# A change to a kernel

A Trainium2 kernel in raw Bass. Each change is traced through the code before it is run; then its result is given, and at the end why.

## The inputs

From the reference program:

~~~python
kernel_name = 'mk_seq_postln_d1_jaxref_r4_83cfb6'
~~~

The reference program's inputs, by name, type and shape:

~~~text
L0_attn_x: float32 [2, 4096, 256]
L0_attn_WA: float32 [16, 256]
L0_attn_WB: float32 [16, 256]
L0_attn_WC: float32 [256, 16]
L0_attn_WD: float32 [256, 256]
L0_attn_bD: float32 [256]
L0_attn_Wg: float32 [256, 256]
L0_attn_bg: float32 [256]
L0_ffn_attention_mask: float32 [4, 1, 1024, 1024]
L0_ffn_position_ids: int32 [4, 1024]
L0_ffn_router_w: float32 [256, 1]
L0_ffn_router_b: float32 [1]
L0_ffn_wq: float32 [256, 256]
L0_ffn_wk: float32 [256, 256]
L0_ffn_wv: float32 [256, 256]
L0_ffn_wo: float32 [256, 256]
L0_ffn_w1: float32 [256, 1024]
L0_ffn_w2: float32 [1024, 256]
L0_ffn_ln1: float32 [256]
L0_ffn_ln2: float32 [256]
~~~

## The kernel

This version passes the check below. Parts that the changes do not touch are left out, as marked.

~~~python
from contextlib import ExitStack
import numpy as np
import concourse.bass as bass
from concourse import mybir
ALU = mybir.AluOpType
ACT = mybir.ActivationFunctionType
F32 = mybir.dt.float32
BF16 = mybir.dt.bfloat16
F32R = mybir.dt.float32r
I32 = mybir.dt.int32
X = mybir.AxisListType.X
P = 128
B, S, D = 2, 4096, 256
N = 16
F = 1024
H, HD = 16, 16
KD = D // P
# ... lines 18 to 21 left out
NT = NG * T
XBUF = 4
XS = 3
BROW = 64
HROWS = 3 * N
K = S // 8
MS = 1024
C = K // P
# ... lines 30 to 38 left out
VALS = 15
# ... lines 40 to 45 left out
HP = 32
# ... lines 47 to 49 left out
M_STORES = MS // P
# ... lines 51 to 73 left out
def build(nc, x_in, WA, WB, WC, WD, bD, Wg, bg, mask_in, pos_in, router_w, router_b,
          wq, wk, wv, wo, w1, w2, ln1, ln2, out):
    with ExitStack() as ctx:
        def sb(name, shape, dt=F32):
            return ctx.enter_context(nc.sbuf_tensor(name, shape, dt))
# ... lines 79 to 85 left out
        mt_dram = [nc.dram_tensor(f"mt_scratch{b}", (MS, K), F32, kind="Internal").ap() for b in range(B)]
        ps = ctx.enter_context(nc.psum_tensor("ps", [P, 8, 512], F32))
        ident = sb("ident", [P, P])
# ... lines 89 to 96 left out
        hn = sb("hn", [P, C, D])
        wab_hi, wab_lo = (sb(f"wab_{n}", [P, KD, 2 * BROW], F32R) for n in ("hi", "lo"))
# ... lines 99 to 142 left out
        slot_b = sb("slot_b", [P, B, 2, NT], BF16)
        at_lo = sb("at_lo", [P, B, C, NT], BF16)
        lo_vals = arena[:, 4096:4096 + B * C * VALS * NT // 2].bitcast(BF16).rearrange(
            "p (b c v n) -> p b c v n", b=B, c=C, v=VALS)
        geq = lo_vals.rearrange("p b c v n -> p b (c v) n")[:, :, 0:CAND, :]
        picked = sb("picked", [P, B, C, VALS])
        pick_f = sb("pick_f", [P, B, 2, C])
        wf_sel = sb("wf_sel", [P, B, C, 3])
# ... lines 151 to 162 left out
        x_sel = [sb(f"x_sel{b}", [P, C, D]) for b in range(B)]
        keep = ob_sb
        pos_tok = sb("pos_tok", [P, B, MS // P], I32)
        pos_last = sb("pos_last", [P, B, 1], I32)
        pos_f = sb("pos_f", [P, B, C])
        trig = [sb(f"trig{b}", [P, 8, C, HD // 2]) for b in range(B)]
        x_lo = under(*[(f"x_lo{j}", [P, KD, GT], F32R) for j in range(XS)])
        big = sb("big", [P, C * MS])
        wraw = big[:, 3 * KD * GT:3 * KD * GT + 4 * D].rearrange("p (m h d) -> p m h d", m=2, h=2)
        m_rows = [m[:, 0:C * MS].rearrange("p (c s) -> p c s", c=C) for m in (big, arena)]
        m_k = [arena2[:, 2048:4096].rearrange("p (c k) -> p c k", c=C), nmask[1]]
        prT = [big[:, n * 2048:(n + 1) * 2048].rearrange("p (h c n) -> p h c n", h=HG, c=C) for n in range(2)]
        hidden_sb = big[:, :].rearrange("p (f n) -> p f n", f=FB)
        m_turned = [[early[n // 4][:, n % 4 * K:(n % 4 + 1) * K] for n in range(MS // P)],
                    [big[:, n * K:(n + 1) * K] for n in range(MS // P)]]
        ms = [sb(f"ms{b}", [P, 6, C]) for b in range(B)]
# ... lines 179 to 187 stand in the diff
        kx = scratch(992, B * 2 * NT, I32).rearrange("p (b k n) -> p b k n", b=B, k=2)
        kb = scratch(1120, B * BYTES * NT, I32).rearrange("p (b k n) -> p b k n", b=B, k=BYTES)
        key = scratch(1376, B * BYTES * NT // 2, BF16).rearrange("p (b k n) -> p b k n", b=B, k=BYTES)
        left = scratch(1504, B * NT // 2, BF16).rearrange("p (b n) -> p b n", b=B)
        w_rest = scratch(1536, B * 3 * NT).rearrange("p (b k n) -> p b k n", b=B, k=3)
# ... lines 193 to 199 stand in the diff
        qkT = [arena[:, 4096 * m:4096 * (m + 1)].bitcast(BF16)[0:ER, 0:H * K].rearrange("r (h n) -> r h n", h=H)
               for m in range(2)]
        at_hi = arena2[:, 0:B * P * NT // 2].bitcast(BF16).rearrange("p (b h n) -> p b h n", b=B, h=P)
        v_odd = sb("v_odd", [P, C * HG * HP])
        v_cur = [v.rearrange("p (c h w) -> p c h w", c=C, h=HG) for v in (arena2[:, 8704:9216], v_odd[:, :])]
        sm = [arena2[:, n * K:(n + 1) * K] for n in range(4)]
        pr = [arena2[:, 2048 + n * K:2048 + (n + 1) * K] for n in range(4)]
        oT = arena2[:, 8192:8704]
        nmax = sb("nmax", [P, C, HG])
        rinv = sb("rinv", [P, C, HG])
        rsum = sb("rsum", [P, C, HG])
        rinv_w = arena2[:, 4096:4608].rearrange("p (c h w) -> p c h w", c=C, h=HG)
# ... lines 212 to 226 left out
        at_ready = sems("at_ready")
        lo_ready = sems("lo_ready")
        rows_picked = sems("rows_picked")
        rest_picked = sems("rest_picked")
        rows_ready = sems("rows_ready")
        x_sel_in = [sems(f"x_sel_in{b}_", C) for b in range(B)]
# ... lines 233 to 240 left out
        mT_ready = sems("mT_ready")
# ... lines 242 to 247 left out
        hn_ready = sems("hn_ready")
        hnT1_done = sems("hnT1_done")
        hnT1_ready = sems("hnT1_ready")
# ... lines 251 to 254 left out
        qk_ready = sems("qk_ready")
        v_ready = sems("v_ready")
        angle_ready = sems("angle_ready")
# ... lines 258 to 300 left out
        rec_done = sem("rec_done")
        g_ready = sem("g_ready")
        u_ready = sem("u_ready")
        t_ready = sem("t_ready")
        s_ready = sem("s_ready")
        var_ready = sem("var_ready")
        rq_ready = sem("rq_ready")
        nb_ready = sem("nb_ready")
        ob_ready = sem("ob_ready")
        r2_ready = sem("r2_ready")
        dve_step = sem("dve_step")
        out_stored = sems("out_stored")
# ... lines 313 to 319 stand in the diff
        units = [(c, h) for c in range(C) for h in range(HG)]
        def hg_is(hg, n):
            return isinstance(hg, int) and hg == n
        def first(b, hg):
            return b == 0 and hg_is(hg, 0)
        def unit_number(b, hg, u):
            return (hg + b * TURNS) * UNITS + u
        def second_out(b, c):
            return ps[:, O_BANKS[c], 0:D] if b == B - 1 else ps[:, 6 + c // 2, (c % 2) * D:(c % 2 + 1) * D]
        def all_turns(body):
            for hg in range(TURNS):
                body(hg)
        def pair_number(b, hg):
            return hg // 2 + b * PAIRS
        def copy_probs(eng, copy, b, hg, u):
# ... lines 335 to 338 left out
            copy(prT[c % 2][:, h, :, :], ps[:, 2 + u % 2, :].rearrange("p (k n) -> p k n", k=C)
# ... lines 340 to 342 left out
        def _(sp):
# ... lines 344 to 348 left out
            sp.dma_start(rw_row[:, :], router_w.rearrange("d a -> a d").broadcast_to((P, D))).then_inc(router_loaded, 16)
            sp.dma_start(rb_col[:, :], router_b.rearrange("(a d) -> a d", a=1).broadcast_to((P, 1))).then_inc(router_loaded, 16)
# ... lines 351 to 359 left out
            for r in range(2):
                for h in range(HG):
                    at = h * HP + r * HD
                    sp.dma_start(wo_pair[at:at + HD, :, :], wo_v[r][h]).then_inc(w2_loaded, 16)
# ... lines 364 to 370 left out
            for b in range(B):
                for n in range(MS // P):
                    sp.wait_ge(mT_ready[b], n + 1)
                    sp.dma_start(mt_dram[b][n * P:(n + 1) * P, :], m_turned[b][n]).then_inc(mT_stored[b], 16)
# ... lines 375 to 378 left out
        def _(pool):
            pool.memset(bias_row[:, :], 0.0).then_inc(bias_zeroed, 1)
            pool.memset(ident[:, :], 0.0).then_inc(ident_ready, 1)
            pool.wait_ge(ident_ready, 1)
            pool.affine_select(out=ident[:, :], in_=ident[:, :], compare_op=ALU.not_equal, fill=1.0, base=0,
# ... lines 384 to 405 left out
            pool.iota(hi_rep[:, :, :], [[1, P], [0, NT]], base=0, channel_multiplier=0,
# ... lines 407 to 409 left out
            for b in range(B):
                pool.iota(vals[:, b, 0, :], [[0, NT]], base=0, channel_multiplier=1,
                          allow_small_or_imprecise_dtypes=True).then_inc(pool_const, 1)
                pool.iota(vals[:, b, 1, :], [[1, NT]], base=0, channel_multiplier=0,
# ... lines 414 to 416 left out
            def total(G, q):
# ... lines 418 to 420 left out
                elif G == 0:
# ... lines 422 to 441 left out
            def positions():
                pool.wait_ge(pos_loaded, 16 * 2 * B)
                steps_p.done(pool.tensor_copy(pos_val[:, :, 0:MS // P], pos_tok[:, :, :]))
                steps_p.link(pool.tensor_copy(pos_val[:, :, MS // P:NT], pos_last[:, :, :].broadcast_to((P, B, NT - MS // P))))
                for k in range(3):
                    steps_p.link(pool.tensor_copy(vals[:, :, POS + k, :], pos_val[:, :, :]))
                    if k < 2:
                        steps_p.link(pool.tensor_tensor(pos_val[:, :, :], pos_val[:, :, :], vals[:, :, POS + k, :], ALU.subtract))
            def factors(b):
# ... lines 451 to 453 left out
                pool.tensor_tensor(Wf[:, b, 1:3, :], r2[:, :, b, :], vr[:, b:b + 1, :].broadcast_to((P, 2, NT)),
                                   ALU.mult).then_inc(factors_ready[b], 1)
                pool.wait_ge(factors_ready[b], 1)
            def split_values(b):
# ... lines 458 to 460 left out
                for k in range(3):
                    v = vals[:, b, 2 + 3 * k:5 + 3 * k, :]
# ... lines 463 to 485 left out
                if G == NG + 1:
                    factors(0)
                if G == NG + 2:
                    split_values(0)
                if G + 1 < NGB:
                    rest_of_h(G + 1)
            factors(1)
            split_values(1)
            def gather(dst, table, index, signal):
                pool.indirect_dma_start(out=dst, out_offset=None, in_=table,
                                        in_offset=bass.IndirectOffsetOnAxis(ap=index, axis=0)).then_inc(signal, 16)
            def rsqrt(dst, src, ready, n, signal):
# ... lines 498 to 504 stand in the diff
                for c in range(C):
                    gather(x_sel[b][:, c, :], out_flat, row_x[:, b, c:c + 1], x_sel_in[b][c])
            def gather_mask_rows(b):
# ... lines 508 to 528 stand in the diff
                    pool.memset(arena2[:, 2048:4096].rearrange("p (n k) -> p n k", n=4)[:, :, K - 1:K],
                                0.0).then_inc(zeroed, 1)
                    pool.wait_ge(zeroed, 3)
                pool.wait_ge(v_ready[b], C)
                def turn_body(hg):
                    turn = hg + b * TURNS
                    if turn >= 2:
                        pool.wait_ge(pv_done, (turn - 1) * C)
                    half = hg % 2 * HD
                    pool.tensor_copy(v_cur[hg % 2][:, :, :, half:half + HD], v_sb[b][:, :, bass.ts(hg, HG * HD)].rearrange(
                        "p c (h w) -> p c h w", h=HG)).then_inc(v_cur_ready, 1)
                turn_body(0)
                if b == 0:
# ... lines 542 to 546 left out
            for b in range(B):
                for part, cs in enumerate(PARTS[b]):
# ... lines 549 to 551 left out
                    for c in cs:
                        n = P - (c == C - 1)
                        pool.wait_ge(fin_ready[b], c + 1)
                        pool.indirect_dma_start(out=out_flat,
                                                out_offset=bass.IndirectOffsetOnAxis(ap=row_x[0:n, b, c:c + 1], axis=0),
                                                in_=x_sel[b][0:n, c, :], in_offset=None).then_inc(scattered, 16)
        @block.tensor
        def _(pe):
            def transposes(G, c):
# ... lines 561 to 563 left out
                elif c == 1:
                    pe.wait_ge(x_lo_ready[0], G + 1)
                for t in range(T):
                    mm = pe.transpose(ps[:, 0, t * P:(t + 1) * P],
                                      x_sb[G % XBUF][:, t, c * P:(c + 1) * P], ident[:, :])
# ... lines 569 to 580 left out
            def gates(G, q):
# ... lines 582 to 584 left out
                for t in range(2):
                    tt = 2 * q + t
                    for c in range(KD):
                        hi, lo = (x[G % XS][:, c, tt * P:(tt + 1) * P] for x in (x_hi, x_lo))
                        o = ps[:, 3 + 2 * q + t, :]
                        pe.matmul(o, hi, wgd_hi[:, c, :], start=(c == 0), stop=False)
                        pe.matmul(o, hi, wgd_lo[:, c, :], start=False, stop=False)
# ... lines 592 to 611 left out
            for c in range(KD):
                for m in range(2):
                    pe.transpose(ps[:, 2, (c * 2 + m) * N:(c * 2 + m + 1) * N],
                                 wab_raw[:, m, c * P:(c + 1) * P], ident[0:N, 0:N])
            for h in range(2):
                mm = pe.transpose(ps[0:HROWS, 5, h * P:(h + 1) * P], wc_raw[:, h, :], ident[:, :])
            mm.then_inc(wt_done, 1)
            transposes(0, 1)
            for c in range(KD):
                for m in range(2):
                    for h in range(2):
                        mm = pe.transpose(ps[:, 3 + c, m * D + h * P:m * D + (h + 1) * P],
                                          wraw[:, m, h, c * P:(c + 1) * P], ident[:, :])
# ... lines 625 to 639 left out
                if G + 1 < NGB:
                    recurrence_inputs(G + 1)
                gates(G, 1)
            def count(b, r):
                pe.wait_ge(geq_ready[b], r + 1)
                for n in range(NT // 4):
                    mm = pe.matmul(ps[:, R_BANK[b], CNT:CNT + 4 * CAND], ones_b[:, :], geq[:, b, :, 4 * n:4 * n + 4],
                                   start=(n == 0), stop=(n == NT // 4 - 1))
                mm.then_inc(cnt_sum[b], 1)
            def flag_sums(b):
                pe.wait_ge(flags_ready[b], 1)
                pe.matmul(ps[:, R_BANK[b], BEL:BEL + 2 * NT], below_b[:, :], flags[:, b, :, :], start=True, stop=True)
# ... lines 652 to 658 stand in the diff
                                   start=(n == 0), stop=(n == NT - 1))
                mm.then_inc(signal[b], 1)
# ... lines 661 to 666 stand in the diff
            for r in range(4, ROUNDS):
                count(1, r - 4)
                count(0, r)
            count(1, 4)
            flag_sums(0)
            count(1, 5)
            count(1, 6)
            pick_rows(0)
# ... lines 675 to 692 stand in the diff
                for c in range(C):
                    pe.wait_ge(qk_ready[1], 3 + c // 2)
                    pe.wait_ge(v_ready[1], 3 + c // 2)
                    for k in range(C):
                        mm = pe.transpose(ps[:, M_BANKS[c], k * P:(k + 1) * P], m_k[0][:, k, c * P:(c + 1) * P], ident[:, :])
                    mm.then_inc(nm_done[0], 1)
            def turn_second_mask_columns():
                pe.wait_ge(m_k_in[1], 16 * C)
                for c in range(C):
                    for k in range(C):
# ... lines 703 to 720 stand in the diff
                pe.wait_ge(w_ready, KD)
                for c in chunks:
                    pe.wait_ge(hnT1_ready[b], c + 1)
                    if c >= 2:
                        pe.wait_ge(qk_ready[b], c - 1)
                        pe.wait_ge(v_ready[b], c - 1)
                    elif b > 0:
                        pe.wait_ge(qk_ready[b - 1], c + C - 1)
                        pe.wait_ge(v_ready[b - 1], c + C - 1)
                    for k in range(KD):
                        mm = pe.matmul(ps[:, 4 + c % 2, :], hnT[:, k, c * P:(c + 1) * P], wqk[:, k, :],
                                       start=(k == 0), stop=(k == KD - 1))
                    mm.then_inc(qk_done[b], 1)
                    for k in range(KD):
                        mm = pe.matmul(ps[:, 6 + c % 2, 0:D], hnT[:, k, c * P:(c + 1) * P], wv_sb[:, k, :],
                                       start=(k == 0), stop=(k == KD - 1))
                    mm.then_inc(v_done[b], 1)
# ... lines 738 to 755 left out
            def attention(b):
# ... lines 757 to 770 left out
                def turn_probs(hg, u):
# ... lines 772 to 777 left out
                    for k in range(C):
                        mm = pe.transpose(ps[:, 2 + u % 2, k * P:(k + 1) * P], pr[u % 4][:, k * P:(k + 1) * P],
                                          ident[:, :])
# ... lines 781 to 798 left out
                def sums(hg, c):
# ... lines 800 to 803 left out
                    pe.transpose(ps[:, 5, c * P:(c + 1) * P], rinv_w[:, c, :, :], ident[:, :]).then_inc(rT_done, 1)
# ... lines 805 to 811 left out
                def turn_body(hg):
# ... lines 813 to 815 left out
                    for u in range(UNITS):
                        if u + AHEAD < UNITS:
                            scores(hg, u + AHEAD)
                        elif not hg_is(hg, TURNS - 1):
# ... lines 820 to 832 left out
            def hidden(b):
                for f in range(FB):
                    if f >= 2:
                        pe.wait_ge(gelu_ready, b * FB + f - 1)
                    for k in range(KD):
                        pe.wait_ge(hnT_ready, b * KD + k + 1)
                        mm = pe.matmul(ps[:, 4 + f % 2, :], w1_sb[:, k, f * P:(f + 1) * P], hnT[:, k, :],
# ... lines 840 to 842 left out
                for f in range(FB):
                    pe.wait_ge(gelu_ready, b * FB + f + 1)
                    mm = pe.matmul(second_out(b, c), hidden_sb[:, f, c * P:(c + 1) * P],
                                   w2_sb[:, f, :], start=(f == 0), stop=(f == FB - 1))
                mm.then_inc(w2_done, 1)
            turn_first_hn(0, 0)
            turn_first_hn(0, 1)
            project(0, range(1))
            turn_first_hn(0, 2)
            pick_rows(1)
            project(0, range(1, 2))
            turn_first_hn(0, 3)
# ... lines 855 to 867 stand in the diff
                if c < 2:
                    project(1, range(2 + c, 3 + c))
            turn_mask_columns()
            for b in range(B):
                attention(b)
                pe.wait_ge(onT_ready, (b + 1) * PAIRS)
                for c in range(C):
                    project_out(b, c, range(PAIRS - 1, PAIRS))
                if b == 0:
                    turn_second_mask_columns()
                    pe.wait_ge(nm_ready[1], 2)
                turn_hn(b)
# ... lines 880 to 888 left out
        def _(act):
# ... lines 890 to 898 left out
            def copy_xT(G, c):
# ... lines 900 to 902 left out
                act.copy(x_hi[G % XS][:, c, :], ps[:, 0, :]).then_inc(x_hi_ready[c], 1)
# ... lines 904 to 914 left out
            def round_h(G):
# ... lines 916 to 920 left out
                act.copy(h_parts[G % 2][0:HROWS, :], h_sb[G % 2][:, :]).then_inc(h_hi_ready, 1)
# ... lines 922 to 930 left out
            def load_positions():
                with nc.allow_non_contiguous_dma("positions by token"):
                    for b in range(B):
                        act.dma_start(pos_tok[:, b, :], pos_in[b].rearrange("(n p) -> p n", p=P)).then_inc(pos_loaded, 16)
                        act.dma_start(pos_last[:, b, :], pos_in[b:b + 1, MS - 1:MS].broadcast_to((P, 1))).then_inc(pos_loaded, 16)
# ... lines 936 to 938 left out
            act.copy(wc_hi[:, :], ps[0:HROWS, 5, 0:D]).then_inc(wt_copied, 1)
            for c in range(KD):
                act.wait_ge(wt_done, c + 2)
                act.copy(wgd_hi[:, c, :], ps[:, 3 + c, :]).then_inc(wt_copied, 1)
# ... lines 943 to 960 left out
                if G < NGB:
                    gate(G, 1)
            act.wait_ge(w2_loaded, 16 * (7 + 2 * HG))
            act.mul(q_gain[:, :], ln_col[:, 0, :], -(HD ** -0.5)).then_inc(gain_ready, 1)
            act.wait_ge(gain_ready, 1)
            for k in range(KD):
                g1, g2 = ln_col[:, 0, k:k + 1], ln_col[:, 1, k:k + 1]
                act.mul(wqk[:, k, 0:D], wqk[:, k, 0:D], q_gain[:, k:k + 1])
                act.mul(wqk[:, k, D:2 * D], wqk[:, k, D:2 * D], g1)
                act.mul(wv_sb[:, k, :], wv_sb[:, k, :], g1)
                act.mul(w1_sb[:, k, :], w1_sb[:, k, :], g2).then_inc(w_ready, 1)
            def copy_first_hnT(b, c):
# ... lines 973 to 979 stand in the diff
                    act.wait_ge(hnT_done, b * KD + k + 1)
# ... lines 981 to 995 stand in the diff
                act.wait_ge(e_parts, 2 * (c + b * C) + 1)
                act.copy(q[:, :, 2:5:2, :], h2[:, 0])
                act.copy(k[:, :, 1:6:4, :], h2[:, 1])
                act.wait_ge(e_parts, 2 * (c + b * C) + 2)
                act.copy(q[:, :, 1, :], q[:, :, 3, :])
                act.copy(k[:, :, 2, :], k[:, :, 3, :]).then_inc(e_ready[1], 1)
            def copy_turned(b, c):
                for half in range(2):
                    act.wait_ge(eT_done[half], c + b * C + 1)
                    act.copy(qkT[0][:, 8 * half:8 * half + 8, c * P:(c + 1) * P],
                             ps[:, :, :].bitcast(BF16)[0:ER, half, :].rearrange("r (h n) -> r h n", h=8)
                             ).then_inc(qT_ready, 1)
            def split(b):
                for c in range(C):
                    more_parts(b, c)
# ... lines 1011 to 1013 left out
            def attention(b):
# ... lines 1015 to 1025 left out
                def copy_heads(hg):
# ... lines 1027 to 1029 left out
                    act.copy(oT[:, :], ps[:, 4, :]).then_inc(oT_ready, 1)
                def turn_body(hg):
                    for u in range(UNITS):
                        exponentials(hg, u)
                        if u == 7 and hg % 2 == 0 and hg > 0:
                            copy_heads(hg - 1)
                        if u % 2 == 0 and u >= 2:
                            copy_probs(act, act.copy, b, hg, u - 2)
                        elif u == 0 and not hg_is(hg, 0):
                            copy_probs(act, act.copy, b, hg - 1, UNITS - 2)
                    if hg_is(hg, TURNS - 1):
                        copy_probs(act, act.copy, b, hg, UNITS - 2)
                        copy_heads(hg)
                all_turns(turn_body)
            def hidden(b):
                for f in range(FB):
                    act.wait_ge(h1_done, b * FB + f + 1)
# ... lines 1047 to 1070 stand in the diff
                    more_parts(0, 2 + c)
                    copy_qk(1, 2 + c)
            for b in range(B):
                attention(b)
                if b == 0:
                    act.wait_ge(nm_done[1], C)
                    for c in range(C):
                        act.copy(nmask[1][:, c, :], ps[:, 2 + c, :]).then_inc(nm_ready[1], 1)
                copy_hnT(b)
                hidden(b)
                if b < B - 1:
                    split(b + 1)
        @block.vector
        def _(dve):
            step = Steps(dve, dve_step)
            dve.wait_ge(ident_ready, 2)
            dve.tensor_copy(ident_b[:, :], ident[:, :])
# ... lines 1088 to 1156 left out
            def compare(b, r):
# ... lines 1158 to 1160 left out
                dve.tensor_tensor(geq[:, b, :, :], src.broadcast_to((P, CAND, NT)), grid[:, r % 2],
                                  ALU.is_ge).then_inc(geq_ready[b], 1)
            def narrow(b, r):
                dve.wait_ge(cnt_sum[b], r + 1)
                step.link(dve.tensor_reduce(counts[:, b, :], ps[:, R_BANK[b], CNT:CNT + 4 * CAND].rearrange(
# ... lines 1166 to 1178 left out
            for m in range(2):
                src = raw[:, :, m].broadcast_to((P, KD, BROW // N, N))
# ... lines 1181 to 1189 left out
            step.link(dve.tensor_reduce(is_lo[:, 0:1], ident[0:HROWS, N:2 * N], X, ALU.add))
# ... lines 1191 to 1227 left out
            def mark(b):
                step.done(dve.tensor_scalar(flags[:, b, 0, :], left[:, b, :], 0.0, None, ALU.is_gt))
                dve.tensor_scalar(flags[:, b, 1, :], left[:, b, :], 0.0, None, ALU.is_equal).then_inc(flags_ready[b], 1)
            def slots(b):
                dve.wait_ge(flags_sum[b], 1)
                tot = ps[:, R_BANK[b], TOT:TOT + 2 * NT].rearrange("p (k n) -> p k n", k=2)
                below = ps[:, R_BANK[b], BEL:BEL + 2 * NT].rearrange("p (k n) -> p k n", k=2)
# ... lines 1235 to 1237 left out
                dve.wait_ge(dve_step, last)
                step.done(dve.tensor_scalar(room[:, b, :], fscan[:, b, 0, NT - 1:NT], -1.0, float(K - 1), ALU.mult, ALU.add))
                step.link(dve.tensor_tensor(rank[:, b], fscan[:, b], tot, ALU.subtract))
                step.link(dve.tensor_tensor(rank[:, b], rank[:, b], below, ALU.add))
                gt, eq = rank[:, b, 0, :], rank[:, b, 1, :]
                s = sel[:, b]
                step.done(dve.scalar_tensor_tensor(s[:, 1], eq, room[:, b, :], gt, ALU.min, ALU.add))
                step.link(dve.scalar_tensor_tensor(s[:, 0], eq, room[:, b, :], flags[:, b, 1, :], ALU.is_lt, ALU.mult))
                step.link(dve.tensor_tensor(s[:, 2], s[:, 0], flags[:, b, 0, :], ALU.add))
                step.link(dve.scalar_tensor_tensor(s[:, 3], s[:, 2], -float(K), s[:, 1], ALU.mult, ALU.add))
                step.link(dve.tensor_scalar(slot_i[:, b, 0], s[:, 3], float(K), None, ALU.add))
                step.done(dve.tensor_scalar(slot_i[:, b, 1], slot_i[:, b, 0], 2, None, ALU.arith_shift_right))
# ... lines 1250 to 1264 stand in the diff
                step.link(dve.tensor_copy(pk, ps[:, R_BANK[b], PICK:PICK + C * 2].rearrange("p (c v) -> p c v", c=C)))
                step.link(dve.scalar_tensor_tensor(pick_f[:, b, 0], pk[:, :, 1], float(P), pk[:, :, 0],
                                                   ALU.mult, ALU.add))
                dve.tensor_scalar(row_x[:, b, :], pick_f[:, b, 0], float(b * S), None, ALU.add).then_inc(rows_ready[b], 1)
                step.link(dve.tensor_scalar(pick_f[:, b, 1], pick_f[:, b, 0], float(MS - 1), None, ALU.min))
                dve.tensor_scalar(row_m[:, b, :], pick_f[:, b, 1], float(b * MS), None, ALU.add).then_inc(rows_ready[b], 1)
                dve.tensor_copy(row_t[:, b, :], pick_f[:, b, 1]).then_inc(rows_ready[b], 1)
            def factors(b):
                dve.wait_ge(rest_picked[b], 1)
                pk = picked[:, b, :, 2:VALS]
                step.link(dve.tensor_copy(pk, ps[:, REST_BANK[b], 0:(VALS - 2) * C].rearrange("p (c v) -> p c v", c=C)))
                step.done(dve.tensor_reduce(wf_sel[:, b], picked[:, b, :, 2:POS].rearrange("p c (k w) -> p c w k", w=3), X, ALU.add))
# ... lines 1277 to 1301 left out
            mark(1)
            factors(0)
            def mean_square(b, sums, out_):
                for c in range(C):
                    last = step.done(dve.tensor_tensor_reduce(
                        rope_a[:, c // 2, (c % 2) * D:(c % 2 + 1) * D], x_sel[b][:, c, :], x_sel[b][:, c, :], 1.0, 0.0, ALU.mult, ALU.add,
                        ms[b][:, sums, c:c + 1]))
                dve.wait_ge(dve_step, last)
                dve.tensor_scalar(ms[b][:, out_, :], ms[b][:, sums, :], 1.0 / D, RMS_EPS, ALU.mult,
                                  ALU.add).then_inc(ms_ready, 1)
            def normalised(b):
                dve.wait_ge(rms_ready, b + 1)
# ... lines 1314 to 1325 stand in the diff
                    tr[:, 0, :, :], pos_f[:, b, :].rearrange("p (c o) -> p c o", o=1).broadcast_to((P, C, HD // 2)),
                    inv_f[:, :].rearrange("p (o k) -> p o k", o=1).broadcast_to((P, C, HD // 2)), ALU.mult))
                step.link(dve.tensor_scalar(tr[:, 1], tr[:, 0], 1.0 / (2 * np.pi), MAGIC, ALU.mult, ALU.add))
                step.link(dve.tensor_scalar(tr[:, 2], tr[:, 1], MAGIC, None, ALU.subtract))
                step.link(dve.scalar_tensor_tensor(tr[:, 1], tr[:, 2], -PI2_A, tr[:, 0], ALU.mult, ALU.add))
                step.link(dve.scalar_tensor_tensor(tr[:, 0], tr[:, 2], -PI2_B, tr[:, 1], ALU.mult, ALU.add))
                step.link(dve.scalar_tensor_tensor(tr[:, 1], tr[:, 2], -PI2_C, tr[:, 0], ALU.mult, ALU.add))
# ... lines 1333 to 1339 stand in the diff
                step.link(dve.tensor_tensor(tr[:, 6], tr[:, 5], tr[:, 5], ALU.mult))
                step.link(dve.tensor_scalar(tr[:, 7], tr[:, 6], -2.0, 1.0, ALU.mult, ALU.add))
            def rope(b, c):
                tr = trig[b]
                hs = lambda ap: ap.rearrange("p (h z k) -> p h z k", z=2, k=HD // 2)
                dve.wait_ge(qk_ready[b], c + 1)
                cos = tr[:, 7, c:c + 1, :].rearrange("p (o z) k -> p o z k", z=1)
                sin = tr[:, 4, c:c + 1, :]
                a, r, q = hs(rope_a[:, c % 2, :]), hs(rope_b[:, c % 2, :]), hs(qk[b][:, c, :])
                if c >= 2:
                    dve.wait_ge(rope_ready[b], c - 1)
                dve.tensor_tensor(a, q, cos.broadcast_to((P, 2 * H, 2, HD // 2)), ALU.mult)
                for z in range(2):
                    last = step.done(dve.tensor_tensor(r[:, :, z], q[:, :, 1 - z],
                                                       sin.broadcast_to((P, 2 * H, HD // 2)), ALU.mult))
# ... lines 1355 to 1367 left out
            def parts(b, c):
# ... lines 1369 to 1373 left out
                src = qk[b][:, c:c + 1, :].rearrange("p o (m h k) -> p (o m) h k", m=2, h=H)
# ... lines 1375 to 1390 left out
            def attention(b):
# ... lines 1392 to 1404 left out
                def inverses(hg, c):
# ... lines 1406 to 1412 left out
                    dve.tensor_copy(rinv_w[:, c, :, half:half + HD], rinv[:, c, :].rearrange("p (h o) -> p h o", o=1)
                                    .broadcast_to((P, HG, HD))).then_inc(rinv_ready, 1)
# ... lines 1415 to 1436 left out
            def residual(b):
                dve.wait_ge(kept_ready[b], C)
                for c in range(C):
                    dve.wait_ge(wo_done, b * C + c + 1)
                    last = step.done(dve.scalar_tensor_tensor(x_sel[b][:, c, :], x_sel[b][:, c, :], wf_sel[:, b, c, 1:2],
                                                              ps[:, O_BANKS[c], 0:D], ALU.mult, ALU.add))
                dve.wait_ge(dve_step, last)
            def add_second(b, cs):
                for c in cs:
                    dve.wait_ge(w2_done, b * C + c + 1 if b == B - 1 else c // 2 * 2 + 2)
                    dve.tensor_tensor(x_sel[b][:, c, :], x_sel[b][:, c, :], second_out(b, c),
                                      ALU.add).then_inc(x2_ready, 1)
            def finish(b, part, cs):
                dve.wait_ge(x2_ready, b * C + cs[-1] + 1)
                for c in cs:
                    last = step.done(dve.scalar_tensor_tensor(keep[b][:, c, :], x_sel[b][:, c, :], wf_sel[:, b, c, 0:1],
                                                              keep[b][:, c, :], ALU.mult, ALU.add))
                dve.wait_ge(dve_step, last)
                for c in cs:
                    last = step.done(dve.bn_stats(stat2[:, c, :], keep[b][:, c, :]))
                dve.wait_ge(dve_step, last)
                for c in cs:
                    last = step.done(dve.bn_aggr(mv2[:, c, :], stat2[:, c, :]))
                dve.wait_ge(dve_step, last)
                dve.tensor_scalar(ms[b][:, 1, cs[0]:cs[-1] + 1], mv2[:, cs[0]:cs[-1] + 1, 1], LN_EPS, None,
                                  ALU.add).then_inc(ve2_ready[b], 1)
                dve.wait_ge(pow3_ready[b], part + 1)
                for c in cs:
                    dve.tensor_scalar(x_sel[b][:, c, :], keep[b][:, c, :], mv2[:, c, 0:1], ms[b][:, 2, c:c + 1],
# ... lines 1466 to 1476 stand in the diff
            for c in range(C):
                if c:
                    value(0, c)
                rope(0, c)
                if c == 1:
# ... lines 1482 to 1490 stand in the diff
            for c in range(C):
                copy_turned(0, c)
                if c < 2:
                    parts(0, 2 + c)
                    value(1, 2 + c)
            copy_mask()
            for b in range(B):
                attention(b)
                residual(b)
                mean_square(b, 3, 4)
                normalised(b)
                if b < B - 1:
# ... lines 1503 to 1528 left out
~~~

## The check

Each version is built for the chip and then run in the instruction-level simulator with its race detector on. The run must end, and the outputs must be finite and agree with the reference within bounds. A version can fail by a data race, a semaphore race, a deadlock, NaN or inf, wrong values, a read of memory that it has not written, or a refusal by the build. The simulator fills memory that was never written with NaN and refuses most reads of bytes that still belong to an earlier tile.

## Change 1, to the kernel above

~~~diff
--- before.py
+++ after.py
@@ -179,9 +179,10 @@
         hnT = sb("hnT", [P, KD, K])
         qk = [sb(f"qk{b}", [P, C, 2 * D]) for b in range(B)]
         hi_rep = qk[1][:, :, :].rearrange("p c d -> p (c d)").bitcast(BF16)[:, 0:P * NT].rearrange("p (h n) -> p h n", h=P)
-        early_qk = qk[0][:, :, :].rearrange("p c d -> p (c d)")
+        v_sb = [sb(f"v_sb{b}", [P, C, D]) for b in range(B)]
         def scratch(at, n, dt=F32):
-            return early_qk[:, at:at + n].bitcast(dt)
+            tile, at = (v_sb[1], at) if at < 992 else (x_sel[1], at - 992)
+            return tile[:, :, :].rearrange("p c d -> p (c d)")[:, at:at + n].bitcast(dt)
         grid = scratch(0, CAND * NT, BF16).rearrange("p (h c n) -> p h c n", h=2, c=CAND)
         vals = scratch(480, B * (VALS + 1) * NT // 2, BF16).rearrange("p (b v n) -> p b v n", b=B, v=VALS + 1)
         flags = vals[:, :, ABOVE:ABOVE + 2, :]
@@ -193,7 +194,6 @@
         pos_val = scratch(1728, B * NT).rearrange("p (b n) -> p b n", b=B)
         onT = sb("onT", [P, PAIRS, K])
         rope_a, rope_b = (arena2[:, n * 1024:(n + 1) * 1024].rearrange("p (c n) -> p c n", c=2) for n in range(2))
-        v_sb = [sb(f"v_sb{b}", [P, C, D]) for b in range(B)]
         e_rest = arena2[:, 4096:5120].rearrange("p (e n) -> p e n", e=2)
         e_sb = [arena2[:, 5120 + e * 1536:6656 + e * 1536].bitcast(BF16).rearrange(
             "p (m h s k) -> p m h s k", m=2, h=H, s=SLOTS) for e in range(2)]
@@ -313,7 +313,8 @@
         out_flat = out.rearrange("b s d -> (b s) d")
         out_rows = out.rearrange("b (g t p) d -> (b g) p t d", p=P, t=T)
         xin_rows = x_in.rearrange("b (g t p) d -> (b g) p t d", p=P, t=T)
-        R_BANK, REST_BANK = (2, 0), (4, 1)
+        R_BANK, REST_BANK = (2, 0), (1, 1)
+        X_BANK = ((2, 3), (3, 3))
         AGGR, CNT, BEL, TOT, PICK = 256, 272, 336, 400, 272
         def tokens(G):
             return G // NG, slice(G % NG * T, G % NG * T + T)
@@ -498,7 +499,6 @@
                 pool.wait_ge(ready, n)
                 pool.tensor_tensor(dst, src, minus_half[:, 0:C], ALU.pow).then_inc(signal, 1)
             mask_rows = mask_in.rearrange("a o s t -> (a o s) t")
-            pool.wait_ge(rows_ready[0], 3)
             for j in range(2):
                 pool.wait_ge(out_stored[j], 16 * NGB // 2)
             def gather_x(b):
@@ -508,21 +508,23 @@
                 for c in range(C):
                     gather(m_rows[b][:, c, :], mask_rows, row_m[:, b, c:c + 1], m_rows_in[b])
             def kept(b):
-                pool.wait_ge(hn_ready[b], C)
+                pool.wait_ge(angle_ready[b], 1)
                 for c in range(C):
+                    pool.wait_ge(x_sel_in[b][c], 16)
                     pool.tensor_scalar(keep[b][:, c, :], x_sel[b][:, c, :], wf_sel[:, b, c, 1:2], keep_m[:, b, c:c + 1],
                                        ALU.mult, ALU.mult).then_inc(kept_ready[b], 1)
             def gather_mask_columns(b):
                 pool.wait_ge(mT_stored[b], 16 * M_STORES)
                 for c in range(C):
                     gather(m_k[b][:, c, :], mt_dram[b], row_t[:, b, c:c + 1], m_k_in[b])
-            gather_x(0)
-            gather_mask_rows(0)
-            pool.wait_ge(rows_ready[1], 3)
-            gather_x(1)
-            gather_mask_rows(1)
-            gather_mask_columns(0)
-            gather_mask_columns(1)
+            for b in range(B):
+                pool.wait_ge(rows_ready[b], 1)
+                gather_x(b)
+                pool.wait_ge(rows_ready[b], 2)
+                gather_mask_rows(b)
+            for b in range(B):
+                pool.wait_ge(rows_ready[b], 3)
+                gather_mask_columns(b)
             for b in range(B):
                 if b == 0:
                     pool.wait_ge(nm_done[0], C)
@@ -652,7 +654,7 @@
                 pe.matmul(ps[:, R_BANK[b], TOT:TOT + 2 * NT], ones_b[:, :], flags[:, b, :, :], start=True,
                           stop=True).then_inc(flags_sum[b], 1)
             def pick(b, lo, hi, bank, at, signal):
-                pe.wait_ge(lo_ready[b], 1)
+                pe.wait_ge(lo_ready[b], 1 if hi == 2 else 2)
                 pe.wait_ge(at_ready[b], 1)
                 for n in range(NT):
                     mm = pe.matmul(ps[:, bank, at:at + C * (hi - lo)], at_hi[:, b, :, n], lo_vals[:, b, :, lo:hi, n],
@@ -661,6 +663,8 @@
             def pick_rows(b):
                 pick(b, 0, 2, R_BANK[b], PICK, rows_picked)
             def pick_rest(b):
+                if b > 0:
+                    pe.wait_ge(angle_ready[b - 1], 1)
                 pick(b, 2, VALS, REST_BANK[b], 0, rest_picked)
             for r in range(4):
                 count(0, r)
@@ -675,18 +679,17 @@
             count(1, 7)
             pick_rest(0)
             flag_sums(1)
-            def turn_mask_rows(b):
+            def turn_mask_rows(b, tiles):
                 pe.wait_ge(m_rows_in[b], 16 * C)
-                for n in range(MS // P):
+                for n in tiles:
                     tile = n + b * (MS // P)
-                    if n == 0:
-                        pe.wait_ge(hnT1_ready[b], C)
-                    if b == 0 and n == 2:
+                    if tile == 0:
+                        pe.wait_ge(hnT1_ready[0], C)
                         pe.wait_ge(angle_ready[1], 1)
-                    if tile >= 4:
-                        pe.wait_ge(mT_ready[(tile - 4) // (MS // P)], (tile - 4) % (MS // P) + 1)
+                    elif tile >= 3:
+                        pe.wait_ge(mT_ready[(tile - 3) // (MS // P)], (tile - 3) % (MS // P) + 1)
                     for c in range(C):
-                        mm = pe.transpose(ps[:, (n + 2) % 4, c * P:(c + 1) * P], m_rows[b][:, c, n * P:(n + 1) * P], ident[:, :])
+                        mm = pe.transpose(ps[:, tile % 3, c * P:(c + 1) * P], m_rows[b][:, c, n * P:(n + 1) * P], ident[:, :])
                     mm.then_inc(mT_done[b], 1)
             def turn_mask_columns():
                 pe.wait_ge(m_k_in[0], 16 * C)
@@ -703,18 +706,18 @@
                         mm = pe.transpose(ps[:, 2 + c, k * P:(k + 1) * P], m_k[1][:, k, c * P:(c + 1) * P], ident[:, :])
                     mm.then_inc(nm_done[1], 1)
             def turn_first_hn(b, c):
-                pe.wait_ge(hn_ready[b], c + 1)
-                if c + b * C >= 2:
-                    pe.wait_ge(hnT1_ready[(c + b * C - 2) // C], (c + b * C - 2) % C + 1)
-                if b > 0:
-                    pe.wait_ge(mT_ready[b - 1], MS // P)
+                pe.wait_ge(x_sel_in[b][c], 16)
+                if b == 0 and c >= 2:
+                    pe.wait_ge(hnT1_ready[0], c - 1)
+                elif b == 1:
+                    pe.wait_ge(hnT1_ready[1], c)
                 for k in range(KD):
-                    mm = pe.transpose(ps[:, 2 + c % 2, k * P:(k + 1) * P], hn[:, c, k * P:(k + 1) * P], ident[:, :])
+                    mm = pe.transpose(ps[:, X_BANK[b][c % 2], k * P:(k + 1) * P], x_sel[b][:, c, k * P:(k + 1) * P], ident[:, :])
                 mm.then_inc(hnT1_done[b], 1)
             def turn_hn(b):
                 for k in range(KD):
                     for c in range(C):
-                        pe.wait_ge(hn_ready[b], C + c + 1)
+                        pe.wait_ge(hn_ready[b], c + 1)
                         mm = pe.transpose(ps[:, 2 + k, c * P:(c + 1) * P], hn[:, c, k * P:(k + 1) * P], ident[:, :])
                     mm.then_inc(hnT_done, 1)
             def project(b, chunks):
@@ -855,13 +858,17 @@
             project(0, range(2, 3))
             pick_rest(1)
             project(0, range(3, C))
-            turn_mask_rows(0)
-            for c in range(2):
+            turn_mask_rows(0, range(3))
+            turn_first_hn(1, 0)
+            project(1, range(1))
+            turn_mask_rows(0, range(3, 5))
+            turn_first_hn(1, 1)
+            project(1, range(1, 2))
+            turn_mask_rows(0, range(5, 8))
+            for c in range(2, C):
                 turn_first_hn(1, c)
-            for c in range(2):
-                project(1, range(c, c + 1))
-                turn_first_hn(1, 2 + c)
-            turn_mask_rows(1)
+            turn_mask_rows(1, range(8))
+            pe.wait_ge(hnT1_ready[1], C)
             pe.wait_ge(mT_ready[1], MS // P)
             for c in range(C):
                 turn_split(0, c)
@@ -973,7 +980,7 @@
                 act.wait_ge(hnT1_done[b], c + 1)
                 if b > 0:
                     act.wait_ge(v_done[b - 1], c + 1)
-                act.copy(hnT[:, :, c * P:(c + 1) * P], ps[:, 2 + c % 2, 0:D].rearrange("p (k n) -> p k n", k=KD)
+                act.copy(hnT[:, :, c * P:(c + 1) * P], ps[:, X_BANK[b][c % 2], 0:D].rearrange("p (k n) -> p k n", k=KD)
                          ).then_inc(hnT1_ready[b], 1)
             def copy_hnT(b):
                 for k in range(KD):
@@ -981,15 +988,16 @@
                     act.copy(hnT[:, k, :], ps[:, 2 + k, :]).then_inc(hnT_ready, 1)
             def copy_qk(b, c):
                 act.wait_ge(qk_done[b], c + 1)
-                act.copy(qk[b][:, c, :], ps[:, 4 + c % 2, :]).then_inc(qk_ready[b], 1)
+                act.wait_ge(angle_ready[b], 1)
+                act.mul(qk[b][:, c, :], ps[:, 4 + c % 2, :], wf_sel[:, b, c, 2:3]).then_inc(qk_ready[b], 1)
             def sines(b):
                 act.wait_ge(angle_ready[b], 1)
                 act.activation(trig[b][:, 4, :, :], trig[b][:, 3, :, :], ACT.Sin)
                 act.activation(trig[b][:, 5, :, :], trig[b][:, 3, :, :], ACT.Sin, scale=0.5).then_inc(sin_ready[b], 1)
-            def copy_mask_rows(b):
-                for n in range(MS // P):
+            def copy_mask_rows(b, tiles):
+                for n in tiles:
                     act.wait_ge(mT_done[b], n + 1)
-                    act.mul(m_turned[b][n], ps[:, (n + 2) % 4, :], -1.0).then_inc(mT_ready[b], 1)
+                    act.mul(m_turned[b][n], ps[:, (n + b * (MS // P)) % 3, :], -1.0).then_inc(mT_ready[b], 1)
             def more_parts(b, c):
                 q, k = e_sb[c % 2][:, 0, :, :, :], e_sb[c % 2][:, 1, :, :, :]
                 h2 = e_sb[c % 2][:, :, :, 0:1, :].broadcast_to((P, 2, H, 2, HD))
@@ -1047,24 +1055,28 @@
                     if b > 0 and f == 0:
                         act.wait_ge(w2_done, (b - 1) * C + C)
                     act.activation(hidden_sb[:, f, :], ps[:, 4 + f % 2, :], ACT.Gelu_apprx_tanh).then_inc(gelu_ready, 1)
-            sines(0)
             for c in range(2):
                 copy_first_hnT(0, c)
+            sines(0)
             copy_qk(0, 0)
             for c in range(2, C):
                 copy_first_hnT(0, c)
                 copy_qk(0, c - 1)
             copy_qk(0, C - 1)
+            copy_mask_rows(0, range(3))
+            copy_first_hnT(1, 0)
+            copy_qk(1, 0)
+            copy_mask_rows(0, range(3, 5))
+            copy_first_hnT(1, 1)
+            more_parts(0, 0)
+            copy_qk(1, 1)
+            copy_mask_rows(0, range(5, 8))
+            for c in range(2, C):
+                copy_first_hnT(1, c)
+            copy_mask_rows(1, range(5))
+            more_parts(0, 1)
+            copy_mask_rows(1, range(5, 8))
             sines(1)
-            copy_mask_rows(0)
-            for c in range(2):
-                copy_first_hnT(1, c)
-            more_parts(0, 0)
-            for c in range(2):
-                copy_first_hnT(1, 2 + c)
-                copy_qk(1, c)
-            more_parts(0, 1)
-            copy_mask_rows(1)
             for c in range(C):
                 copy_turned(0, c)
                 if c < 2:
@@ -1250,15 +1262,18 @@
                 step.link(dve.tensor_scalar(slot_i[:, b, 2], slot_i[:, b, 0], C - 1, None, ALU.bitwise_and))
                 step.link(dve.tensor_copy(slot_b[:, b], slot_i[:, b, 1:3, :]))
             def one_hots(b):
-                dve.tensor_tensor(at_hi[:, b], slot_b[:, b, 0:1, :].broadcast_to((P, P, NT)), hi_rep[:, :, :],
-                                  ALU.is_equal).then_inc(at_ready[b], 1)
                 step.link(dve.tensor_tensor(
                     at_lo[:, b], slot_b[:, b, 1:2, :].broadcast_to((P, C, NT)),
                     lo_row[:, :].rearrange("p (c o) -> p c o", o=1).broadcast_to((P, C, NT)), ALU.is_equal))
+                def place(v0, v1):
+                    dve.tensor_tensor(
+                        lo_vals[:, b, :, v0:v1], at_lo[:, b].rearrange("p c (o n) -> p c o n", o=1).broadcast_to((P, C, v1 - v0, NT)),
+                        vals[:, b:b + 1, v0:v1, :].broadcast_to((P, C, v1 - v0, NT)), ALU.mult).then_inc(lo_ready[b], 1)
+                place(0, 2)
+                dve.tensor_tensor(at_hi[:, b], slot_b[:, b, 0:1, :].broadcast_to((P, P, NT)), hi_rep[:, :, :],
+                                  ALU.is_equal).then_inc(at_ready[b], 1)
                 dve.wait_ge(parts_ready[b], 1)
-                dve.tensor_tensor(
-                    lo_vals[:, b], at_lo[:, b].rearrange("p c (o n) -> p c o n", o=1).broadcast_to((P, C, VALS, NT)),
-                    vals[:, b:b + 1, 0:VALS, :].broadcast_to((P, C, VALS, NT)), ALU.mult).then_inc(lo_ready[b], 1)
+                place(2, VALS)
             def rows(b):
                 dve.wait_ge(rows_picked[b], 1)
                 pk = picked[:, b, :, 0:2]
@@ -1314,12 +1329,6 @@
                 for c in range(C):
                     dve.tensor_scalar(hn[:, c, :], x_sel[b][:, c, :], ms[b][:, 5, c:c + 1], None,
                                       ALU.mult).then_inc(hn_ready[b], 1)
-            def first_normalised(b, c):
-                dve.wait_ge(x_sel_in[b][c], 16)
-                if b > 0:
-                    dve.wait_ge(hnT1_done[b - 1], c + 1)
-                dve.tensor_scalar(hn[:, c, :], x_sel[b][:, c, :], wf_sel[:, b, c, 2:3], None,
-                                  ALU.mult).then_inc(hn_ready[b], 1)
             def angles(b):
                 tr = trig[b]
                 step.link(dve.tensor_tensor(
@@ -1333,7 +1342,8 @@
                 dve.tensor_scalar(tr[:, 3], tr[:, 1], PI_MAX, -PI_MAX, ALU.min, ALU.max).then_inc(angle_ready[b], 1)
             def value(b, c):
                 dve.wait_ge(v_done[b], c + 1)
-                dve.tensor_copy(v_sb[b][:, c, :], ps[:, 6 + c % 2, 0:D]).then_inc(v_ready[b], 1)
+                dve.tensor_scalar(v_sb[b][:, c, :], ps[:, 6 + c % 2, 0:D], wf_sel[:, b, c, 2:3], None,
+                                  ALU.mult).then_inc(v_ready[b], 1)
             def cosines(b):
                 tr = trig[b]
                 dve.wait_ge(sin_ready[b], 1)
@@ -1466,11 +1476,7 @@
                                       ALU.subtract, ALU.mult).then_inc(fin_ready[b], 1)
             angles(0)
             slots(1)
-            for c in range(2):
-                first_normalised(0, c)
             one_hots(1)
-            for c in range(2, C):
-                first_normalised(0, c)
             cosines(0)
             value(0, 0)
             rows(1)
@@ -1482,9 +1488,6 @@
                     factors(1)
                     angles(1)
                     parts(0, 0)
-                if c == 2:
-                    for n in range(C):
-                        first_normalised(1, n)
             parts(0, 1)
             for c in range(2):
                 value(1, c)
~~~

### Trace

1. Inventory, in diff order.
- `scratch` moves from `qk[0]` to `v_sb[1]` (at < 992) and `x_sel[1]`; `v_sb` is declared earlier.
- `REST_BANK` (4,1) becomes (1,1); `X_BANK` is ((2,3),(3,3)).
- Pool: an initial wait goes; `kept` waits on `angle_ready` and `x_sel_in`; gathers wait on `rows_ready` 1, 2, 3 separately.
- PE: `pick` waits on `lo_ready` 1 or 2; `pick_rest(1)` waits on `angle_ready[0]`; mask tiles use banks `tile % 3`; `turn_first_hn` reads `x_sel`; `turn_hn` counts `hn_ready` from 1; the order is interleaved.
- ACT: bank indices, scaling in `copy_qk`, new order.
- DVE: `one_hots` is split, `first_normalised` removed, and `value` scales.

2. Does the scratch fit? C = 4, D = 256, so each tile has 1024 words per partition. NT is 4096/128 = 32. `grid` takes 0..480; `vals` takes 2·16·16 = 512 words, 480..992. The second tile starts with `kx` at 0..128; `kb` at 128, `key` at 384, `left` at 512 and `w_rest` at 544..736; `pos_val` takes 64 words, 736..800. No view straddles a tile. Total space does not change.

3. Can `gather_x(1)` overwrite live scratch in `x_sel[1]`? It waits on `rows_ready[1]` ≥ 1. DVE issues that increment in `rows(1)`, after `one_hots(1)`, whose `dve.wait_ge(parts_ready[1], 1)` comes earlier. So Pool's reads of `w_rest` and `pos_val` are complete, even though `lo_ready` 1 no longer implies it. `left` is last read in `mark(1)`; its second instruction signals `flags_ready[1]`, passed through PE to `flags_sum[1]`, which `slots(1)` awaits. This closes.

4. Can `value(1, c)` overwrite `vals` in `v_sb[1]`? The last reader is `place(2, VALS)` for b = 1, which signals `lo_ready[1]` = 2. PE waits for that in `pick_rest(1)` before any `project(1, ...)`, and `value(1, 0)` waits on `v_done[1]`. PE reads of `flags` are older still. Covered.

5. Split one-hots. `step.link` increments and waits, as its use between dependent operations shows, so `place(0, 2)` sees `at_lo`. It reads `vals` rows 0 and 1, the iotas counted by `pool_const`. For b = 1 the earlier `parts_ready[0]` wait orders the older Pool iotas. For b = 0 the ordering DVE wait is in left-out lines; `hi_rep` was already read with no `parts_ready` wait. `pick_rows` needs `lo_ready` 1 and `at_ready` 1; `pick_rest` needs 2. Both `lo_ready` increments come from DVE in order.

6. Bank 1 for both rest picks. `pick_rest(1)` starts a fresh group over columns 0..52 that `factors(0)` reads. `angle_ready[0]` is raised in `angles(0)`, after `factors(0)`. Closed for b = 1. Bank 1's user before `pick_rest(0)` is not printed; the `at_ready[0]` wait puts all earlier DVE work before it.

7. Banks of the first transposes. (0,0) uses bank 2, formerly holding rows 0's pick; `x_sel_in[0][0]` follows `rows_ready[0]` ≥ 1, incremented after the copy of `pk`. (0,1) uses bank 3. (0,2) waits `hnT1_ready[0]` ≥ 1 and (0,3) waits ≥ 2. Batch 1 always uses bank 3: (1,0) follows the `hnT1_ready[0]` ≥ 4 wait in mask tile 0; (1,1), (1,2), (1,3) wait 1, 2, 3. The final `hnT1_ready[1]` ≥ 4 closes bank 3. ACT reads the same `X_BANK` index.

8. Mask tiles. Tile 0 in bank 0 waits `angle_ready[1]`, after `rows(1)` read that bank; the same wait frees bank 1 from `factors(1)`. Tile 2 in bank 2 is covered by `hnT1_ready[0]` ≥ 4. Tile 3 waits `mT_ready[0]` 1; tile 7 waits 5; tile 8 uses bank 2 and waits `mT_ready[0]` 6 (tile 5, bank 2); tile 10 waits 8; tile 11 waits `mT_ready[1]` 1; tile 15 in bank 0 waits 5, tile 12. ACT computes `(n + 8b) % 3`, the same bank. `mT_ready[1]` ≥ 8 precedes `turn_split`.

9. SBUF under the mask. `m_turned[1]` lies in `big`, which is `m_rows[0]`. ACT writes it after `mT_done[1]` ≥ 1, when PE has completed all tiles of batch 0; the Trainium skill's TensorE page states that matmuls complete in program order. `m_k[0]` lies over `at_hi[:, 1]`; `mT_stored[0]` at 128 implies tiles issued after `pick_rest(1)`. Both ordered.

10. Deadlock by hand. PE: turns (0,0), (0,1), project 0, turn (0,2), `pick_rows(1)`, project 1, turn (0,3), project 2, `pick_rest(1)`, project 3. ACT: copies 0 and 1, `sines(0)`, `copy_qk(0, 0)`, copy 2, `copy_qk(0, 1)`, and so on. DVE gives `angle_ready[0]` before needing any projection. `factors(1)` needs `pick_rest(1)`, behind project 2, which asks `qk_ready[0]` and `v_ready[0]` ≥ 1. Later PE goes tiles 0..2, turn (1,0), project(1,0), tiles 3..4, turn (1,1), project(1,1), tiles 5..7, turns (1,2), (1,3), all tiles of 1; ACT consumes them in that order. `more_parts(0, 0)` needs `parts(0, 0)`, issued by DVE after `angles(1)`. `more_parts(0, 1)` needs `parts(0, 1)`, with PE blocked on nothing DVE requires. No cycle appears.

11. Values. Transposing raw `x_sel` and scaling q, k and v rows afterwards by `wf_sel[:, b, c, 2:3]` is the same per-token factor, since projection is linear and gains sit on the weights. All three outputs have tokens on partitions, chunk c. ACT reads `wf_sel` after `angle_ready[b]`; DVE wrote it itself, and its own `step.link` waits in `angles(b)` follow that write. `hn_ready` now counts only from `normalised`, and `turn_hn` waits c + 1, consistently.

12. `kept(b)` waits for the x gather and for `angle_ready[b]`, which follows `factors(b)` for `wf_sel` and `keep_m`; `residual` still waits `kept_ready`. `copy_first_hnT(1, c)` still waits `v_done[0]` before overwriting `hnT`. `copy_qk(1, 0)` overwrites `hi_rep` after `at_ready[1]` reached PE.

13. Weighing. No printed place leaves a failure. The riskiest access is the indirect gather into `x_sel[1]` over the scratch; `dve.wait_ge(parts_ready[b], 1)` ahead of `rows(1)` closes it. Residual doubt is the unprinted use of bank 1 and the b = 0 iota wait. The forecast is a pass.

Verdict before the run: it passes the check (chance of passing: 77 in 100).

### Result

The version passed the check. It also gave the right result on a Trainium2 chip.

## Why change 1 passed

A near version failed with a data race:

~~~text
RaceCondition: Single-core race (core 0)
WRITE(qk0) without proper synchronization with prior op READ(qk0) which is DVE instruction #595, but this WRITE is only synchronized with DVE instructions through #594.
Prior Instruction I-6574 : DVE TensorTensor wait:S[parts_ready1]>=1 out=[dt.bfloat16@arena_set+10176:[[16384, 128], [480, 4], [1, 416]]] in=[dt.bfloat16@at_lo_set+128:[[256, 128], [32, 4], [0, 13], [1, 32]], dt.bfloat16@qk0_set+1536:[[4096, 128], [0, 4], [1, 416]]] op=AluOpType.mult  update:S[lo_ready1]++1
[cut]
~~~

From that version to this one:

~~~diff
--- before.py
+++ after.py
@@ -180,7 +180,8 @@
         qk = [sb(f"qk{b}", [P, C, 2 * D]) for b in range(B)]
         hi_rep = qk[1][:, :, :].rearrange("p c d -> p (c d)").bitcast(BF16)[:, 0:P * NT].rearrange("p (h n) -> p h n", h=P)
-        early_qk = qk[0][:, :, :].rearrange("p c d -> p (c d)")
+        v_sb = [sb(f"v_sb{b}", [P, C, D]) for b in range(B)]
         def scratch(at, n, dt=F32):
-            return early_qk[:, at:at + n].bitcast(dt)
+            tile, at = (v_sb[1], at) if at < 992 else (x_sel[1], at - 992)
+            return tile[:, :, :].rearrange("p c d -> p (c d)")[:, at:at + n].bitcast(dt)
         grid = scratch(0, CAND * NT, BF16).rearrange("p (h c n) -> p h c n", h=2, c=CAND)
         vals = scratch(480, B * (VALS + 1) * NT // 2, BF16).rearrange("p (b v n) -> p b v n", b=B, v=VALS + 1)
@@ -194,5 +195,4 @@
         onT = sb("onT", [P, PAIRS, K])
         rope_a, rope_b = (arena2[:, n * 1024:(n + 1) * 1024].rearrange("p (c n) -> p c n", c=2) for n in range(2))
-        v_sb = [sb(f"v_sb{b}", [P, C, D]) for b in range(B)]
         e_rest = arena2[:, 4096:5120].rearrange("p (e n) -> p e n", e=2)
         e_sb = [arena2[:, 5120 + e * 1536:6656 + e * 1536].bitcast(BF16).rearrange(
~~~

The risk is in where `scratch` lives. This change splits `one_hots`, so `pick_rows(1)` waits only for `lo_ready[1]` = 1 and `at_ready[1]`. `place(2, VALS)` follows both and still reads `vals`.

In the near version `vals` lay in `qk[0]`. The message names that read as DVE #595: it updates `lo_ready1`, and its bf16 offset 1536 is word 768 (480 + 256 + 32), spanning 768 to 975, within chunk 1 of `qk[0]`. The message does not name the writer. It is likely `copy_qk(0, 1)`, whose `qk_done[0]` ≥ 2 comes from a projection issued after `pick_rows(1)`. That chain covers `at_hi`, likely #594, and not #595. In the kernel before the change, one `lo_ready[1]` increment followed the whole `lo_vals` operation, and `pick_rows` waited for it.

Here `vals` lies in `v_sb[1]`. Its next writer, `value(1, c)`, waits for `v_done[1]`, and PE issues those projections after `pick_rest(1)`, which waits for `lo_ready[1]` = 2. The part in `x_sel[1]` is overwritten only after `rows_ready[1]`, which `rows(1)` raises later than `dve.wait_ge(parts_ready[b], 1)`. The rule is that, for compute instructions, a wait chain or an explicit drain must cover the last reader before the write.

The trace in hindsight. Step 4 decided it: it follows the last reader of `vals`, `place(2, VALS)`, through `lo_ready[1]` = 2 and `pick_rest(1)` to `value(1, c)`, the ordering that the near version lacked for `qk[0]`. Step 3 does the same for `x_sel[1]`, and step 13 ranks that access as riskiest, although the near run failed over `vals`. Steps 3, 5, 6 and 12 lean partly on left-out lines: the increment of `parts_ready`, the wait for the first iotas, the earlier user of bank 1 and the writer of `keep_m`. The pass settles the doubts about the iotas and bank 1 for the simulator; the chip run gave right values.

To carry over. When one signalled operation is split so that consumers may start after its first part, check every buffer that the later part still reads. A wait chain or an explicit drain ahead of the next writer must cover the later part's reads, as the wait for `lo_ready[1]` = 2 does here.
